# A change to a kernel

A Trainium2 kernel in raw Bass. Each change is traced through the code before it is run; then its result is given, and at the end why.

## The inputs

The reference program's inputs, by name, type and shape:

~~~text
L0_attn_hidden_states: float32 [4, 256, 512]
L0_attn_Wqkv: float32 [512, 544]
L0_attn_Wo: float32 [512, 512]
L0_ffn_qweight_gu: uint32 [64, 2752]
L0_ffn_qzeros_gu: uint32 [4, 344]
L0_ffn_scales_gu: float32 [4, 2752]
L0_ffn_g_idx_gu: int32 [512]
L0_ffn_qweight_down: uint32 [172, 512]
L0_ffn_qzeros_down: uint32 [10, 64]
L0_ffn_scales_down: float32 [10, 512]
L0_ffn_g_idx_down: int32 [1376]
~~~

## The kernel

This version passes the check below. Parts that the changes do not touch are left out, as marked.

~~~python
from contextlib import ExitStack
import numpy as np
import concourse.bass as bass
from concourse import mybir
F32 = mybir.dt.float32
F32R = mybir.dt.float32r
BF16 = mybir.dt.bfloat16
I32 = mybir.dt.int32
U32 = mybir.dt.uint32
ALU = mybir.AluOpType
ACT = mybir.ActivationFunctionType
AX_X = mybir.AxisListType.X
P = 128
EPS = 1e-5
def alibi_slopes(n):
    cp2 = 2 ** int(np.floor(np.log2(n)))
    base = 2.0 ** (-2.0 ** (-(np.log2(cp2) - 3)))
    return [float(np.float32(v)) for v in base ** np.arange(1, n + 1, dtype=np.float64)]
class Steps:
    def __init__(self, eng, sem, base=0):
        self.eng, self.sem, self.base, self.n = eng, sem, base, 0
    def did(self, ins):
        ins.then_inc(self.sem, 1)
        self.n += 1
    def wait(self):
        self.eng.wait_ge(self.sem, self.base + self.n)
def macaron_block(nc, x_in, w_qkv, w_o, qw_gu, qz_gu, sc_gu, gi_gu, qw_d, qz_d, sc_d, gi_d, out):
    B, S, D = x_in.shape
    T = B * S
    HD = (w_qkv.shape[1] - D) // 2
    NH = D // HD
    F = qw_d.shape[0] * 8
    G_GU, G_D = sc_gu.shape[0], sc_d.shape[0]
    TT = T // P
    KT = D // P
    NJ = (F + P - 1) // P
    HALF = 4 * P
    NHALF = T // HALF
    JA = 3
    FA, FB = JA * P, F - JA * P
    NG = NH // 4
    SLOPES = alibi_slopes(NH)
    RC = 2 * F + D
    KC = D + F
    EARLY = 3 * P
    assert (D, HD, S, TT % 4, NHALF) == (512, 16, 2 * P, 0, 2)
    def jw(j):
        return min(P, F - j * P)
    x_tiles = x_in.rearrange("b (t p) d -> (b t) p d", p=P)
    out_tiles = out.rearrange("b (t p) d -> (b t) p d", p=P)
    spill = nc.dram_tensor("gate_up_tail", (P, 2 * KT * 2 * FB), F32, kind="Internal").ap()
    at = [(nc.sbuf_base + 31) // 32 * 32]
    def place(name, shape, dt, size):
        t = nc.alloc_sbuf_tensor_at(name, shape, dt, offset=at[0])
        n = int(np.prod(shape[1:])) * size
        at[0] += (n + 31) // 32 * 32
        return t
    x = place("x", [P, TT, D], F32, 4)
    w_a = place("w_a", [P, 2, KT, 2, FA], F32R, 4)
    w_d = place("w_d", [P, 2, NJ, D], F32R, 4)
    xt_at = at[0]
    xt = place("xt", [P, 2, KT, HALF], F32R, 4)
    xn = place("xn", [P, 2, D], F32, 4)
    ident = place("ident", [P, P], F32, 4)
    dist = place("dist", [P, 3, P], F32, 4)
    pid = place("pid", [P, 4], I32, 4)
    shifts = place("shifts", [P, 1], I32, 4)
    row32 = place("row32", [P, 1], F32, 4)
    headmask = place("headmask", [P, 4], F32, 4)
    hsel = place("hsel", [P, 1], F32, 4)
    stats = place("stats", [P, 4, 6], F32, 4)
    mv = place("mv", [P, TT, 2], F32, 4)
    rstd = place("rstd", [P, TT], F32, 4)
    nwt = place("nwt", [P, 2, 4], F32, 4)
    nmax = place("nmax", [P, 4, 4], F32, 4)
    dq_at = at[0]
    table = place("table", [P, RC], BF16, 2)
    onehot = place("onehot", [P, KC], BF16, 2)
    raw = place("raw", [P, 4, 512], I32, 4)
    wf = place("wf", [P, 2, 512], F32, 4)
    ff_at = at[0] = max(at[0], dq_at + 4 * (KT * (D + 9 * HD) + KT * D + KT * S))
    sil = place("sil", [P, 2, HALF], F32, 4)
    hf = place("hf", [P, 2, HALF], F32, 4)
# ... lines 84 to 94 left out
    at[0] = dq_at
    wqkv = place("wqkv", [P, KT, D + 9 * HD], F32, 4)
    wo = place("wo", [P, KT, D], F32, 4)
    xa = place("xa", [P, KT, S], F32, 4)
    assert at[0] <= ff_at
    at[0] = ff_at
    sc = place("sc", [P, 4, 4 * P], F32, 4)
    at_t = place("at_t", [P, 2, KT, S], F32, 4)
    assert at[0] <= tail_at
    qp = place("qp", [P, 2, NG, S], F32R, 4)
    kp = place("kp", [P, 2, 2, 4, S], F32R, 4)
    vp = place("vp", [P, 2, 2, 4 * (64 + HD)], F32, 4)
    pt = place("pt", [P, 2, 12 * P], F32, 4)
    rden = place("rden", [P, 2, S], F32, 4)
    sums = place("sums", [P, 2, 8], F32, 4)
    inv = place("inv", [P, 2, 8], F32, 4)
    inv16 = place("inv16", [P, 2, 8, HD], F32, 4)
    assert at[0] <= top, (at[0], top)
    assert top <= nc.sbuf_usable_end, (top, nc.sbuf_usable_end)
    ctx = ExitStack()
    with ctx:
        bank = [ctx.enter_context(nc.psum_tensor(f"bank{n}", [P, 512], F32)) for n in range(8)]
        acc = bank[0:4]
        gate_ps, up_ps, z_ps, s_ps = bank[4], bank[5], bank[6], bank[7]
        def sem(name):
            return ctx.enter_context(nc.semaphore(name))
# ... lines 121 to 156 left out
        h_lo = sem("h_lo_ready")
        down_ok = sem("down_done")
        x_upd = sem("x_updated")
        vp_set = sem("v_blocks_set")
        a_xt = sem("attn_xt_ready")
        a_kv = sem("kv_projected")
        a_q = sem("q_projected")
        a_qhi = sem("q_hi_ready")
        a_qlo = sem("q_lo_ready")
        a_khi = sem("k_hi_padded")
        a_klo = sem("k_lo_padded")
        a_vp = sem("v_padded")
        a_s = sem("scores_done")
        a_sb = sem("scores_biased")
        a_max = sem("max_ready")
        a_exp = sem("exp_done")
        a_pt = sem("exp_transposed")
        a_ptc = sem("exp_t_copied")
        a_pv = sem("pv_done")
# ... lines 176 to 183 left out
        NC = 3 * NJ
        LAST = NG * B - 1
        early_gu = slice(0, EARLY)
        strips = vp[:, :, :, :].rearrange("p b k (h n) -> p b k h n", n=64 + HD)
        def tile_no(kind, s, t):
            return {"ffn": 4 * s + t + (8 if s >= 2 else 0), "attn": 8 + 2 * s + t}[kind]
        def chunk(c):
            if c < 2:
                return 0, c
            if c == NC - 1:
                return NJ - 1, 2
            j, kind = divmod(c - 2, 3)
            return (j, 2) if kind == 2 else (j + 1, kind)
        chunk_no = {chunk(c): c for c in range(NC)}
        def w_gu(part, kt, gu, j):
            if j < JA:
                return w_a[:, part, kt, gu, j * P:(j + 1) * P]
            return w_b[:, part, kt, gu, (j - JA) * P:(j - JA) * P + jw(j)]
        def dq_dst(part, c):
            j, kind = chunk(c)
            if kind == 2:
                return w_d[0:jw(j), part, j, :]
            if j < JA:
                return w_a[:, part, 2 * kind:2 * kind + 2, :, j * P:(j + 1) * P]
            return w_b[:, part, 2 * kind:2 * kind + 2, :, (j - JA) * P:(j - JA) * P + jw(j)]
        def chunk_of(buf, c):
            j, kind = chunk(c)
            if kind == 2:
                return buf[0:jw(j), 0:D]
            return buf[:, 0:4 * jw(j)].rearrange("p (k g n) -> p k g n", k=2, g=2)
        def gu_cols(t, cols):
            return t[:, 0:2 * F].rearrange("p (g n) -> p g n", g=2)[:, :, cols]
        @block.sync
        def _(sp):
            def load_raw(c):
                j, kind = chunk(c)
                if c >= 4:
                    sp.wait_ge(dq_mul, c - 3)
                if kind == 2:
                    src = bass.AP(qw_d.tensor, j * (P // 8) * D, [[D, jw(j) // 8], [0, 8], [1, D]])
                    sp.dma_start(raw[0:jw(j), c % 4, :], src).then_inc(raw_in[c % 4], 16)
                    return
                for k in range(2):
                    for g in range(2):
                        row0 = (2 * kind + k) * (P // 8)
                        src = bass.AP(qw_gu.tensor, row0 * 2 * F + g * F + j * P,
                                      [[2 * F, P // 8], [0, 8], [1, jw(j)]])
                        n = (2 * k + g) * jw(j)
                        sp.dma_start(raw[:, c % 4, n:n + jw(j)], src).then_inc(raw_in[c % 4], 16)
            for t in range(4):
                sp.dma_start(x[:, t, :], x_tiles[t]).then_inc(x_in_s[t], 16)
            sp.dma_start(gint[:, D:KC], bass.AP(gi_d.tensor, 0, [[0, P], [1, F]])).then_inc(gi_d_in, 16)
            for c in range(4):
                load_raw(c)
            for t in range(4, TT):
                sp.dma_start(x[:, t, :], x_tiles[t]).then_inc(x_in_s[4], 16)
            for c in range(4, NC):
                load_raw(c)
            sp.wait_ge(w_lo, NC)
            qkv_rows = w_qkv.rearrange("(k p) n -> p k n", p=P)
            sp.dma_start(wqkv[:, :, 0:D], qkv_rows[:, :, 0:D]).then_inc(aw_in, 16)
            sp.dma_start(wqkv[:, :, D + 8 * HD:D + 9 * HD], qkv_rows[:, :, D + HD:D + 2 * HD])\
                .then_inc(aw_in, 16)
            for k in range(KT):
                src = qkv_rows[:, k, D:D + HD].unsqueeze(1).to_broadcast([P, 8, HD])
                sp.dma_start(wqkv[:, k, D:D + 8 * HD].rearrange("p (c n) -> p c n", c=8), src)\
                    .then_inc(aw_in, 16)
            sp.dma_start(wo[:, :, :], w_o.rearrange("(k p) n -> p k n", p=P)).then_inc(aw_in, 16)
            tail = w_b[:, :, :, :, :].bitcast(F32).rearrange("p a k g n -> p (a k g n)")
            sp.dma_start(spill, tail).then_inc(spilled, 16)
            sp.wait_ge(spilled, 16)
            sp.wait_ge(a_pv, LAST + 1)
            sp.wait_ge(a_norm, LAST + 1)
            sp.dma_start(tail, spill).then_inc(refilled, 16)
            sp.wait_ge(refilled, 16)
            for t in range(TT):
                sp.wait_ge(x_upd, TT + t + 1)
                sp.dma_start(out_tiles[t], x[:, t, :]).then_inc(stored, 16)
            sp.wait_ge(stored, 16 * TT)
        @block.gpsimd
        def _(pool):
            st = Steps(pool, pool_step)
            st.did(nc.gpsimd.iota(pid[:, 0:1], [[0, 1]], base=0, channel_multiplier=1))
            nc.gpsimd.memset(zraw[:, :], 0).then_inc(zeroed, 1)
            nc.gpsimd.memset(gu_cols(sraw[0:32, :], slice(EARLY, F)), 0.0).then_inc(zeroed, 1)
            st.did(nc.gpsimd.memset(ident[:, :], 0.0))
            st.did(nc.gpsimd.iota(dist[:, 0, :], [[1, P]], base=0, channel_multiplier=-1,
                                  allow_small_or_imprecise_dtypes=True))
            st.did(nc.gpsimd.iota(dist[:, 1:3, :], [[P, 2], [1, P]], base=-P, channel_multiplier=-1,
                                  allow_small_or_imprecise_dtypes=True))
            st.wait()
            nc.gpsimd.affine_select(out=ident[:, :], in_=ident[:, :], compare_op=ALU.not_equal, fill=1.0,
# ... lines 276 to 298 left out
        def _(act):
            act.wait_ge(zeroed, 1)
            act.dma_start(zraw[96:96 + G_GU, 0:F // 4], qz_gu).then_inc(z_in, 16)
            act.dma_start(zraw[96:96 + G_D, F // 4:RC // 8], qz_d).then_inc(z_in, 16)
            act.dma_start(gint[:, 0:D], bass.AP(gi_gu.tensor, 0, [[0, P], [1, D]])).then_inc(gi_in, 16)
            act.wait_ge(zeroed_a, 2)
            gu3 = sc_gu.rearrange("r (g n) -> r g n", g=2)
            act.dma_start(gu_cols(sraw[0:G_GU, :], early_gu), gu3[:, :, early_gu]).then_inc(sa_in, 16)
            act.dma_start(sraw[0:G_D, 2 * F:RC], sc_d).then_inc(sa_in, 16)
            act.wait_ge(zeroed, 2)
            act.dma_start(gu_cols(sraw[0:G_GU, :], slice(EARLY, F)), gu3[:, :, EARLY:F]).then_inc(sb_in, 16)
            act.wait_ge(z_unpacked, 8)
            nc.scalar.copy(gu_cols(table[96:128, :], early_gu), gu_cols(zint[96:128, :], early_gu))\
                .then_inc(z_tab, 1)
            nc.scalar.copy(table[96:128, 2 * F:RC], zint[96:128, 2 * F:RC]).then_inc(z_tab, 1)
            def xt_high(s, t):
                act.wait_ge(tr_ok, tile_no("ffn", s, t) + 1)
                src = bank[6 + t % 2][:, :].rearrange("p (k n) -> p k n", k=KT)
                nc.scalar.copy(xt[:, 0, :, t * P:(t + 1) * P], src).then_inc(xt_hi, 1)
            def dq_high(c):
                act.wait_ge(dq_mul, c + 1)
                nc.scalar.copy(dq_dst(0, c), chunk_of(wf[:, c % 2, :], c)).then_inc(w_hi, 1)
            def silu(s, j):
                n = NJ * s + j
                act.wait_ge(gate_ok, n + 1)
                if n >= 2:
                    act.wait_ge(h_ok, n - 1)
                nc.scalar.activation(sil[0:jw(j), n % 2, :], gate_ps[0:jw(j), :], ACT.Silu)\
                    .then_inc(sil_ok, 1)
            def h_high(s, j):
                n = NJ * s + j
                act.wait_ge(h_ok, n + 1)
                if n >= 2:
                    act.wait_ge(down_ok, n - 1)
                nc.scalar.copy(hs[0:jw(j), n % 2, 0, :], hf[0:jw(j), n % 2, :]).then_inc(h_hi, 1)
            def x_copy(b):
                for t in range(2):
                    act.wait_ge(tr_ok, tile_no("attn", b, t) + 1)
                    nc.scalar.copy(xa[:, :, t * P:(t + 1) * P],
                                   bank[6 + t][:, :].rearrange("p (k n) -> p k n", k=KT)).then_inc(a_xt, 1)
            def k_high(b):
                act.wait_ge(a_kv, b + 1)
                for h in range(4):
                    nc.scalar.activation(kp[:, b % 2, 0, h, :], bank[6][:, 0:S], ACT.Copy,
                                         scale=headmask[:, h:h + 1]).then_inc(a_khi, 1)
            def q_high(b, i):
                act.wait_ge(a_q, 2 * b + i + 1)
                for g in range(4 * i, 4 * i + 4):
                    src = bank[7 - i][64 * (g % 2):64 * (g % 2) + 64, (g // 2 % 2) * S:(g // 2 % 2 + 1) * S]
                    nc.scalar.activation(qp[0:64, b % 2, g, :], src, ACT.Copy, scale=HD ** -0.5)\
                        .then_inc(a_qhi, 1)
            def scale_rest(r):
                rows = slice(64 - 32 * r, 96 - 32 * r)
                if r == 0:
                    act.wait_ge(sb_in, 16)
                else:
                    act.wait_ge(s_sub, r)
                nc.scalar.copy(gu_cols(table[rows, :], slice(EARLY, F)),
                               gu_cols(sraw[0:32, :], slice(EARLY, F))).then_inc(s_conv, 1)
            for t in range(4):
                xt_high(0, t)
            nc.scalar.copy(gu_cols(table[96:128, :], slice(EARLY, F)),
                           gu_cols(zint[96:128, :], slice(EARLY, F))).then_inc(z_tab, 1)
            scale_rest(0)
            dq_high(0)
# ... lines 364 to 392 left out
            def exps(n):
                act.wait_ge(a_max, n + 1)
                g, u = divmod(n, 3)
                if u == 0 and g >= 2:
                    act.wait_ge(a_inv, g - 1)
                heads, w, first = (4, P, 0) if u == 0 else (2, S, 2 + 2 * u)
                for h in range(heads):
                    r = sc[:, n % 4, h * w:(h + 1) * w]
                    ins = nc.scalar.activation(r, r, ACT.Exp, bias=nmax[:, n % 4, h:h + 1],
                                               accum_out=sums[:, g % 2, first + h:first + h + 1])
                ins.then_inc(a_exp, 1)
            def exp_t(n):
                g, u = divmod(n, 3)
                act.wait_ge(a_pt, n + 1)
                heads = pt[:, g % 2, :].rearrange("p (h n) -> p h n", h=4)
                if u == 0:
                    dst, src = heads[:, :, 0:P], bank[2 + n % 2][:, :].rearrange("p (h n) -> p h n", h=4)
                else:
                    dst = heads[:, 2 * u - 2:2 * u, P:3 * P]
                    src = bank[2 + n % 2][:, :].rearrange("p (h n) -> p h n", h=2)
                nc.scalar.copy(dst, src).then_inc(a_ptc, 1)
            def between(m):
                b, g = divmod(m, NG)
                if b + 1 < B:
                    if g == 1:
                        x_copy(b + 1)
                    if g == 3:
                        k_high(b + 1)
                    if g in (4, 5):
                        q_high(b + 1, g - 4)
                elif g in (4, 5):
                    xt_high(2, 2 * g - 8)
                    xt_high(2, 2 * g - 7)
            def rden_copy(g):
                act.wait_ge(a_pv, g + 1)
                if g >= 2:
                    act.wait_ge(a_norm, g - 1)
                nc.scalar.copy(rden[0:64, g % 2, :], bank[4 + g % 2][0:64, S:2 * S]).then_inc(a_rden, 1)
            for n in range(3):
                exps(n)
# ... lines 433 to 453 left out
        def _(dve):
            st = Steps(dve, dve_step)
            def moments(tiles):
                for t in tiles:
                    st.did(nc.vector.bn_stats(stats[:, t % 4, :], x[:, t, :]))
                st.wait()
                for t in tiles:
                    st.did(nc.vector.bn_aggr(mv[:, t, :], stats[:, t % 4, :]))
            def rstd_seed(half):
                a, u, y = nwt[:, 0, :], nwt[:, 1, :], rstd[:, 4 * half:4 * half + 4]
                st.wait()
                st.did(nc.vector.tensor_scalar(a, mv[:, 4 * half:4 * half + 4, 1], EPS, None, ALU.add))
                st.wait()
                st.did(nc.vector.tensor_scalar(u.bitcast(I32), a.bitcast(I32), 1, None,
                                               ALU.logical_shift_right))
                st.wait()
                st.did(nc.vector.tensor_scalar(y.bitcast(I32), u.bitcast(I32), -1.0, float(0x5f3759df),
                                               ALU.mult, ALU.add))
                st.did(nc.vector.tensor_scalar(a, a, -0.5, None, ALU.mult))
            def rstd_step(half):
                a, u, y = nwt[:, 0, :], nwt[:, 1, :], rstd[:, 4 * half:4 * half + 4]
                st.wait()
                st.did(nc.vector.tensor_tensor(u, y, y, ALU.mult))
                st.wait()
                st.did(nc.vector.tensor_tensor(u, u, a, ALU.mult))
                st.wait()
                st.did(nc.vector.scalar_tensor_tensor(out=y, in0=u, scalar=1.5, in1=y, op0=ALU.add,
                                                      op1=ALU.mult))
            def rstds(half):
                rstd_seed(half)
                for _ in range(3):
                    rstd_step(half)
                st.wait()
            def xn_tile(n, tile):
                if n >= 2:
                    dve.wait_ge(tr_ok, n - 1)
                nc.vector.tensor_scalar(xn[:, n % 2, :], x[:, tile, :], mv[:, tile, 0:1],
                                        rstd[:, tile:tile + 1], ALU.subtract, ALU.mult).then_inc(xn_ok, 1)
            def xt_low(s, t):
                dve.wait_ge(xt_hi, 4 * s + t + 1)
                src = bank[6 + t % 2][:, :].rearrange("p (k n) -> p k n", k=KT)
                nc.vector.tensor_tensor(xt[:, 1, :, t * P:(t + 1) * P], src,
                                        xt[:, 0, :, t * P:(t + 1) * P].bitcast(F32), ALU.subtract)\
                    .then_inc(xt_lo, 1)
            def ffn_xn(s, t):
                xn_tile(tile_no("ffn", s, t), 4 * (s % 2) + t)
            def dequant(c):
                j, kind = chunk(c)
                dve.wait_ge(raw_in[c % 4], sum(16 if chunk(k)[1] == 2 else 64
                                               for k in range(c % 4, c + 1, 4)))
                rows = jw(j) if kind == 2 else P
                flat = raw[0:rows, c % 4, 0:(D if kind == 2 else 4 * jw(j))]
                st.did(nc.vector.tensor_scalar(flat, flat, shifts[0:rows, :], 15,
                                               ALU.logical_shift_right, ALU.bitwise_and))
                if c >= 2:
                    dve.wait_ge(w_lo, c - 1)
# ... lines 510 to 517 left out
            def h_mul(s, j):
                n = NJ * s + j
                dve.wait_ge(up_ok, n + 1)
                dve.wait_ge(sil_ok, n + 1)
                if n >= 2:
                    dve.wait_ge(h_hi, n - 1)
                nc.vector.tensor_tensor(hf[0:jw(j), n % 2, :], sil[0:jw(j), n % 2, :],
                                        up_ps[0:jw(j), :], ALU.mult).then_inc(h_ok, 1)
            def h_low(s, j):
                n = NJ * s + j
                dve.wait_ge(h_hi, n + 1)
                nc.vector.tensor_tensor(hs[0:jw(j), n % 2, 1, :], hf[0:jw(j), n % 2, :],
                                        hs[0:jw(j), n % 2, 0, :].bitcast(F32), ALU.subtract)\
                    .then_inc(h_lo, 1)
            def ffn_out(s, tiles=range(4)):
                dve.wait_ge(down_ok, NJ * (s + 1))
                for t in tiles:
                    r = x[:, 4 * (s % 2) + t, :]
                    nc.vector.scalar_tensor_tensor(out=r, in0=acc[t][:, :], scalar=0.5, in1=r,
                                                   op0=ALU.mult, op1=ALU.add).then_inc(x_upd, 1)
            nc.vector.memset(gu_cols(sraw[0:32, :], early_gu), 0.0).then_inc(zeroed_a, 1)
            nc.vector.memset(sraw[0:32, 2 * F:RC], 0.0).then_inc(zeroed_a, 1)
            dve.wait_ge(pool_step, 1)
            st.did(nc.vector.tensor_scalar(shifts[:, :], pid[:, 0:1], 7, 2, ALU.bitwise_and,
                                           ALU.logical_shift_left))
            st.did(nc.vector.tensor_scalar(pid[:, 1:2], pid[:, 0:1], 31, None, ALU.bitwise_and))
            st.did(nc.vector.tensor_scalar(pid[:, 2:3], pid[:, 0:1], 63, 4, ALU.bitwise_and,
                                           ALU.logical_shift_right))
            st.wait()
            nc.vector.tensor_copy(row32[:, :], pid[:, 1:2]).then_inc(rows_ok, 1)
            st.did(nc.vector.tensor_copy(hsel[:, :], pid[:, 2:3]))
            st.wait()
            for h in range(4):
                st.did(nc.vector.tensor_scalar(headmask[:, h:h + 1], hsel[:, :], float(h), None,
                                               ALU.is_equal))
            for t in range(4):
                dve.wait_ge(x_in_s[t], 16)
                st.did(nc.vector.bn_stats(stats[:, t, :], x[:, t, :]))
            st.wait()
            for t in range(4):
                st.did(nc.vector.bn_aggr(mv[:, t, :], stats[:, t, :]))
            dve.wait_ge(z_in, 32)
            z = zint[96:128, :].rearrange("p (w e) -> p w e", e=8)
            for e in range(8):
                nc.vector.tensor_scalar(z[:, :, e], zraw[96:128, :], 4 * e, 15,
                                        ALU.logical_shift_right, ALU.bitwise_and).then_inc(z_unpacked, 1)
            rstds(0)
            ffn_xn(0, 0)
# ... lines 566 to 580 left out
            for row0 in (64, 32, 0):
                for cols in (lambda t: gu_cols(t, early_gu), lambda t: t[:, 2 * F:RC]):
                    ins = nc.vector.tensor_copy(cols(table[row0:row0 + 32, :]), cols(sraw[0:32, :]))
                    if row0 == 0:
                        ins.then_inc(s_early, 1)
                    else:
                        st.did(ins)
                if row0 > 0:
# ... lines 589 to 597 left out
            def scale_remainder(r):
                dve.wait_ge(s_conv, r + 1)
                rows = slice(64 - 32 * r, 96 - 32 * r)
                cols = gu_cols(sraw[0:32, :], slice(EARLY, F))
                nc.vector.tensor_tensor(cols, cols, gu_cols(table[rows, :], slice(EARLY, F)),
                                        ALU.subtract).then_inc(s_sub, 1)
                dve.wait_ge(s_sub, r + 1)
            scale_remainder(0)
            dve.wait_ge(x_in_s[4], 64)
            for j in range(NJ):
# ... lines 608 to 610 left out
                if j + 1 < NJ:
                    dequant(3 * j + 3)
                else:
                    for t in range(2):
                        xt_low(1, t)
# ... lines 616 to 634 left out
            for j in range(NJ):
# ... lines 636 to 638 left out
                    dve.wait_ge(x_upd, 4)
                    moments(range(4))
                if j == 3:
                    rstds(0)
                    for t in range(2):
                        xn_tile(tile_no("attn", 0, t), t)
            def k_low(b):
                if b == 0:
                    dve.wait_ge(vp_set, 1)
                dve.wait_ge(a_khi, 4 * b + 4)
                for kt in range(2):
                    v4 = bank[6][:, S + kt * HD * 4:S + (kt + 1) * HD * 4].rearrange("p (h n) -> p h n", h=4)
                    nc.vector.tensor_copy(strips[:, b % 2, kt, :, 0:HD], v4).then_inc(a_vp, 1)
                for h in range(4):
                    nc.vector.scalar_tensor_tensor(out=kp[:, b % 2, 1, h, :], in0=bank[6][:, 0:S],
                                                   scalar=headmask[:, h:h + 1],
                                                   in1=kp[:, b % 2, 0, h, :].bitcast(F32),
                                                   op0=ALU.mult, op1=ALU.subtract).then_inc(a_klo, 1)
            def q_low(b, i):
                dve.wait_ge(a_qhi, NG * b + 4 * i + 4)
                for g in range(4 * i, 4 * i + 4):
                    src = bank[7 - i][64 * (g % 2):64 * (g % 2) + 64, (g // 2 % 2) * S:(g // 2 % 2 + 1) * S]
                    nc.vector.scalar_tensor_tensor(out=qp[64:128, b % 2, g, :], in0=src, scalar=HD ** -0.5,
                                                   in1=qp[0:64, b % 2, g, :].bitcast(F32),
                                                   op0=ALU.mult, op1=ALU.subtract).then_inc(a_qlo, 1)
            def attn_out(b, t):
                dve.wait_ge(a_y, 2 * b + t + 1)
                r = x[:, 2 * b + t, :]
                nc.vector.tensor_tensor(r, bank[7 - t][:, :], r, ALU.add).then_inc(a_x, 1)
            k_low(0)
            q_low(0, 0)
            ffn_out(1, range(0, 2))
            def unit(n):
                return (4, P) if n % 3 == 0 else (2, S)
            def biased(n):
                g, u = divmod(n, 3)
# ... lines 675 to 677 left out
                heads, w = unit(n)
                d = dist[:, 0, :] if u == 0 else dist[:, 1:3, :].rearrange("p a b -> p (a b)")
                for h in range(heads):
                    slope = SLOPES[4 * (g % NG) + (h if u == 0 else 2 * u - 2 + h)]
                    ins = nc.vector.scalar_tensor_tensor(
                        out=sc[:, n % 4, h * w:(h + 1) * w], in0=d, scalar=slope,
                        in1=bank[n % 2][:, h * w:(h + 1) * w], op0=ALU.mult, op1=ALU.add)
                ins.then_inc(a_sb, 1)
            def maxima(n):
                heads, w = unit(n)
                dve.wait_ge(a_sb, n + 1)
                nc.vector.tensor_reduce(nmax[:, n % 4, 0:heads],
                                        sc[:, n % 4, :].rearrange("p (h n) -> p h n", h=heads),
                                        AX_X, ALU.max, negate=True).then_inc(a_max, 1)
            def inverses(g):
                dve.wait_ge(a_exp, 3 * g + 3)
                nc.vector.reciprocal(inv[:, g % 2, :], sums[:, g % 2, :]).then_inc(a_inv, 1)
            def inverse_copies(g):
                dve.wait_ge(a_inv, g + 1)
                if g >= 2:
                    dve.wait_ge(a_pv, g - 1)
                nc.vector.tensor_copy(inv16[:, g % 2, :, :],
                                      inv[:, g % 2, :].unsqueeze(2).to_broadcast([P, 8, HD]))\
                    .then_inc(a_inv16, 1)
            def normalise(g):
                o, b = bank[4 + g % 2], g // NG
                dve.wait_ge(a_rden, g + 1)
                r = 64 * (g % 2)
                nc.vector.tensor_tensor(at_t[r:r + 64, b % 2, g % NG // 2, :], o[0:64, 0:S],
                                        rden[0:64, g % 2, :], ALU.mult).then_inc(a_norm, 1)
# ... lines 708 to 720 left out
                        xn_tile(tile_no("attn", b + 2, t), 2 * b + 4 + t)
# ... lines 722 to 752 left out
                xn_tile(tile_no("attn", 1, t), 2 + t)
# ... lines 754 to 796 left out
        def _(pe):
            def transposes(n, ps):
                pe.wait_ge(xn_ok, n + 1)
                for k in range(KT):
                    ins = nc.tensor.transpose(ps[:, k * P:(k + 1) * P], xn[:, n % 2, k * P:(k + 1) * P],
                                              ident[:, :])
                ins.then_inc(tr_ok, 1)
            def ffn_transposes(s, t):
                if t >= 2:
                    pe.wait_ge(xt_lo, 4 * s + t - 1)
                transposes(tile_no("ffn", s, t), bank[6 + t % 2])
            def broadcasts(c):
# ... lines 809 to 816 left out
                for ps, lo, hi in ((z_ps, 96, 128), (s_ps, 0, 96)):
# ... lines 818 to 820 left out
                    else:
                        for k in range(2):
                            kt = 2 * kind + k
                            ins = nc.tensor.matmul(
                                ps[:, 2 * k * jw(j):2 * (k + 1) * jw(j)].rearrange("p (g n) -> p g n", g=2),
                                onehot[lo:hi, kt * P:(kt + 1) * P],
                                gu_cols(table[lo:hi, :], slice(j * P, j * P + jw(j))), start=True, stop=True)
                ins.then_inc(dq_bc, 1)
            PARTS = ((0, 0), (1, 0), (0, 1))
            def gate_up(s, j, gu):
# ... lines 831 to 838 left out
                if n >= 1:
                    pe.wait_ge(*((sil_ok, n) if gu == 0 else (h_ok, n)))
                ps = (gate_ps, up_ps)[gu]
                for k in range(KT):
# ... lines 843 to 845 left out
                    for q, (a, b) in enumerate(PARTS):
                        ins = nc.tensor.matmul(ps[0:jw(j), :], w_gu(a, k, gu, j), xt[:, b, k, :],
                                               start=(k == 0 and q == 0), stop=(k == KT - 1 and q == 2))
                ins.then_inc((gate_ok, up_ok)[gu], 1)
            def down(s, j):
                n = NJ * s + j
                pe.wait_ge(h_hi, n + 1)
                pe.wait_ge(h_lo, n + 1)
                if s == 0:
                    pe.wait_ge(w_hi, chunk_no[j, 2] + 1)
                    pe.wait_ge(w_lo, chunk_no[j, 2] + 1)
                if s in (1, 3) and j == 0:
                    pe.wait_ge(x_upd, 4 * s)
                for t in range(4):
                    for q, (a, b) in enumerate(PARTS):
                        ins = nc.tensor.matmul(acc[t][:, :], hs[0:jw(j), n % 2, a, t * P:(t + 1) * P],
                                               w_d[0:jw(j), b, j, :],
                                               start=(j == 0 and q == 0), stop=(j == NJ - 1 and q == 2))
                ins.then_inc(down_ok, 1)
            def project_k(b):
                pe.wait_ge(a_xt, 2 * b + 2)
                if b == 0:
                    pe.wait_ge(aw_in, 16 * (KT + 3))
                for k in range(KT):
                    nc.tensor.matmul(bank[6][:, 0:S], wqkv[:, k, D:D + 8 * HD], xa[:, k, :], start=(k == 0),
                                     stop=(k == KT - 1))
            def project_v(kt):
                for k in range(KT):
                    v_cols = wqkv[:, k, D + 8 * HD:D + 9 * HD].unsqueeze(1).to_broadcast([P, 4, HD])
                    o = bank[6][:, S + kt * 4 * HD:S + (kt + 1) * 4 * HD].rearrange("p (h n) -> p h n", h=4)
                    ins = nc.tensor.matmul(o, xa[:, k, kt * P:(kt + 1) * P], v_cols,
                                           start=(k == 0), stop=(k == KT - 1))
                if kt == 1:
                    ins.then_inc(a_kv, 1)
            def project_q(b, i, steps):
                if i == 1 and steps[0] == 0:
                    pe.wait_ge(a_klo, 4 * b + 4)
                    pe.wait_ge(a_vp, 2 * b + 2)
                for n in steps:
                    m, k = divmod(n, KT)
                    ins = nc.tensor.matmul(bank[7 - i][:, m * S:(m + 1) * S],
                                           wqkv[:, k, (2 * i + m) * P:(2 * i + m + 1) * P], xa[:, k, :],
                                           start=(k == 0), stop=(k == KT - 1))
                if steps[-1] == 2 * KT - 1:
                    ins.then_inc(a_q, 1)
            def scores(n):
                g, u = divmod(n, 3)
                b = g // NG
                if n < 2:
                    pe.wait_ge(x_upd, 4 + n + 1)
                else:
                    pe.wait_ge(a_sb, n - 1)
                if u == 0:
                    pe.wait_ge(a_qlo, g + 1)
                    if g % NG == 0:
                        pe.wait_ge(a_klo, 4 * b + 4)
                for part in range(2):
                    if u == 0:
                        q, k = qp[:, b % 2, g % NG, 0:P], kp[:, b % 2, part, :, 0:P]
                    else:
                        q, k = qp[:, b % 2, g % NG, P:S], kp[:, b % 2, part, 2 * u - 2:2 * u, :]
                    ins = nc.tensor.matmul(bank[n % 2][:, :].rearrange("p (h n) -> p h n", h=k.shape[1]),
                                           q, k, start=(part == 0), stop=(part == 1))
                ins.then_inc(a_s, 1)
            def exp_transposes(n):
                pe.wait_ge(a_exp, n + 1)
                if n >= 2:
                    pe.wait_ge(a_ptc, n - 1)
                for i in range(4):
                    ins = nc.tensor.transpose(bank[2 + n % 2][:, i * P:(i + 1) * P],
                                              sc[:, n % 4, i * P:(i + 1) * P], ident[:, :])
                ins.then_inc(a_pt, 1)
            def weighted_values(g, heads):
                b = g // NG
                if heads[0] == 0:
                    if g % NG == 0:
                        pe.wait_ge(a_vp, 2 * b + 2)
                    if g >= 2:
                        pe.wait_ge(a_norm, g - 1)
                pe.wait_ge(a_ptc, 3 * g + (3 if heads[-1] >= 2 else 2))
                o = bank[4 + g % 2]
                for h in heads:
                    e = 3 * P * h
                    nc.tensor.matmul(o[0:64, 0:S], vp[:, b % 2, 0, h * 64:(h + 1) * 64], pt[:, g % 2, e:e + S],
                                     start=(h == 0), stop=False, skip_group_check=True)
                    nc.tensor.matmul(o[0:64, P:S], vp[:, b % 2, 1, h * 64:(h + 1) * 64],
                                           pt[:, g % 2, e + S:e + S + P], start=False, stop=(h == 3),
                                           skip_group_check=True)
                if heads[-1] == 3:
                    pe.wait_ge(a_inv16, g + 1)
                    for t in range(2):
                        src = inv16[:, g % 2, 4 * t:4 * t + 4, :].rearrange("p h n -> p (h n)")
                        ins = nc.tensor.transpose(o[0:64, S + t * P:S + (t + 1) * P], src, ident[:, :])
                    ins.then_inc(a_pv, 1)
            def project_out(b, t, steps):
                pe.wait_ge(a_norm, NG * (b + 1))
                for k in steps:
                    ins = nc.tensor.matmul(bank[7 - t][:, :], at_t[:, b % 2, k, t * P:(t + 1) * P],
                                           wo[:, k, :], start=(k == 0), stop=(k == KT - 1))
                if steps[-1] == KT - 1:
                    ins.then_inc(a_y, 1)
            def extra(m, u):
                b, g = divmod(m, NG)
                if b + 1 < B:
                    if g == 0 and u >= 1:
                        if u == 1:
                            pe.wait_ge(a_qlo, NG * (b + 1))
                            if b >= 2:
                                pe.wait_ge(a_x, 2 * (b - 1))
                        transposes(tile_no("attn", b + 1, u - 1), bank[5 + u])
                    if g == 2 and u == 0:
                        project_k(b + 1)
                    if g == 2 and u >= 1:
                        project_v(u - 1)
                    if g in (3, 4):
                        project_q(b + 1, g - 3, (range(0, 2), range(2, 5), range(5, 8))[u])
                elif g in (3, 4) and u >= 1:
                    if g == 3:
                        pe.wait_ge(a_x, 2 * (b - 1))
                    ffn_transposes(2, 2 * (g - 3) + u - 1)
                g0 = 5 if b + 1 < B else 6
                if b >= 1 and g in (g0, g0 + 1):
                    if u == 0:
                        if b + 1 < B:
                            pe.wait_ge(a_qlo, NG * (b + 1) + 4 * (g - 4))
                        else:
                            pe.wait_ge(xt_lo, 12)
                    project_out(b - 1, g - g0, (range(0, 1), range(1, 2), range(2, 4))[u])
            pe.wait_ge(consts, 1)
            for t in range(2):
                ffn_transposes(0, t)
            for t in range(2, 4):
                ffn_transposes(0, t)
            pe.wait_ge(s_early, 2)
            pe.wait_ge(z_tab, 2)
# ... lines 981 to 984 left out
            for j in range(NJ):
# ... lines 986 to 990 left out
                if j + 1 < NJ:
                    broadcasts(3 * j + 4)
                else:
                    pe.wait_ge(dq_mul, NC)
                    ffn_transposes(1, 0)
                    ffn_transposes(1, 1)
                if j >= 1:
                    down(0, j - 1)
            ffn_transposes(1, 2)
            ffn_transposes(1, 3)
            down(0, NJ - 1)
            for j in range(NJ):
                gate_up(1, j, 0)
                if j == 5:
                    for t in range(2):
                        transposes(tile_no("attn", 0, t), bank[6 + t])
                gate_up(1, j, 1)
                if j == NJ - 1:
                    project_k(0)
                    project_v(0)
                    project_v(1)
                    project_q(0, 0, range(2 * KT))
                if j >= 1:
                    down(1, j - 1)
            down(1, NJ - 1)
            pe.wait_ge(consts, 3)
            for n in range(3):
                scores(n)
                if n == 1:
                    project_q(0, 1, range(2 * KT))
            for m in range(LAST + 1):
                for u in range(3):
                    if m < LAST:
                        scores(3 * m + 3 + u)
                    exp_transposes(3 * m + u)
                    if m >= 1:
                        weighted_values(m - 1, (range(0, 2), range(2, 3), range(3, 4))[u])
                    extra(m, u)
            weighted_values(LAST, range(4))
# ... lines 1030 to 1034 left out
            for j in range(1, NJ):
                gate_up(2, j, 0)
                gate_up(2, j, 1)
                if j == NJ - 1:
                    pe.wait_ge(a_x, TT)
                    ffn_transposes(3, 0)
                    ffn_transposes(3, 1)
                down(2, j - 1)
            ffn_transposes(3, 2)
            ffn_transposes(3, 3)
            down(2, NJ - 1)
            for j in range(NJ):
# ... lines 1047 to 1051 left out
_INS = ["L0_attn_hidden_states", "L0_attn_Wqkv", "L0_attn_Wo", "L0_ffn_qweight_gu", "L0_ffn_qzeros_gu",
        "L0_ffn_scales_gu", "L0_ffn_g_idx_gu", "L0_ffn_qweight_down", "L0_ffn_qzeros_down",
        "L0_ffn_scales_down", "L0_ffn_g_idx_down"]
def kernel(**inputs):
# ... lines 1056 to 1059 left out
    for name in _INS:
# ... lines 1061 to 1064 left out
        args.append(nc.dram_tensor(f"in_{name}", a.shape, mybir.dt.from_np(a.dtype), kind="ExternalInput").ap())
    shape = inputs["L0_attn_hidden_states"].shape
    out = nc.dram_tensor("out", shape, F32, kind="ExternalOutput").ap()
# ... lines 1068 to 1071 left out
~~~

## The check

Each version is built for the chip and then run in the instruction-level simulator with its race detector on. The run must end, and the outputs must be finite and agree with the reference within bounds. A version can fail by a data race, a semaphore race, a deadlock, NaN or inf, wrong values, a read of memory that it has not written, or a refusal by the build. The simulator fills memory that was never written with NaN and refuses most reads of bytes that still belong to an earlier tile.

## Change 1, to the kernel above

~~~diff
--- before.py
+++ after.py
@@ -66,7 +66,7 @@
     pid = place("pid", [P, 4], I32, 4)
     shifts = place("shifts", [P, 1], I32, 4)
     row32 = place("row32", [P, 1], F32, 4)
-    headmask = place("headmask", [P, 4], F32, 4)
+    headmask = place("headmask", [P, 2], F32, 4)
     hsel = place("hsel", [P, 1], F32, 4)
     stats = place("stats", [P, 4, 6], F32, 4)
     mv = place("mv", [P, TT, 2], F32, 4)
@@ -101,8 +101,8 @@
     sc = place("sc", [P, 4, 4 * P], F32, 4)
     at_t = place("at_t", [P, 2, KT, S], F32, 4)
     assert at[0] <= tail_at
-    qp = place("qp", [P, 2, NG, S], F32R, 4)
-    kp = place("kp", [P, 2, 2, 4, S], F32R, 4)
+    qp = place("qp", [P, 2, NH // 2, S], F32R, 4)
+    kp = place("kp", [P, 2, 2, S], F32R, 4)
     vp = place("vp", [P, 2, 2, 4 * (64 + HD)], F32, 4)
     pt = place("pt", [P, 2, 12 * P], F32, 4)
     rden = place("rden", [P, 2, S], F32, 4)
@@ -163,6 +163,7 @@
         a_q = sem("q_projected")
         a_qhi = sem("q_hi_ready")
         a_qlo = sem("q_lo_ready")
+        a_qdup = [sem(f"q_rows_repeated{i}") for i in range(2)]
         a_khi = sem("k_hi_padded")
         a_klo = sem("k_lo_padded")
         a_vp = sem("v_padded")
@@ -195,6 +196,8 @@
             j, kind = divmod(c - 2, 3)
             return (j, 2) if kind == 2 else (j + 1, kind)
         chunk_no = {chunk(c): c for c in range(NC)}
+        def q_splits(b, i):
+            return 4 * (2 * b + i + 1)
         def w_gu(part, kt, gu, j):
             if j < JA:
                 return w_a[:, part, kt, gu, j * P:(j + 1) * P]
@@ -252,6 +255,13 @@
             tail = w_b[:, :, :, :, :].bitcast(F32).rearrange("p a k g n -> p (a k g n)")
             sp.dma_start(spill, tail).then_inc(spilled, 16)
             sp.wait_ge(spilled, 16)
+            for b in range(B):
+                for i in range(2):
+                    sp.wait_ge(a_qlo, q_splits(b, i))
+                    if b >= 1:
+                        sp.wait_ge(a_qdup[i], 16 * b)
+                    rows = qp[:, b % 2, 8 * i:8 * i + 8, :].bitcast(F32)
+                    sp.dma_start(rows[64:128], rows[0:64]).then_inc(a_qdup[i], 16)
             sp.wait_ge(a_pv, LAST + 1)
             sp.wait_ge(a_norm, LAST + 1)
             sp.dma_start(tail, spill).then_inc(refilled, 16)
@@ -338,15 +348,15 @@
                                    bank[6 + t][:, :].rearrange("p (k n) -> p k n", k=KT)).then_inc(a_xt, 1)
             def k_high(b):
                 act.wait_ge(a_kv, b + 1)
-                for h in range(4):
-                    nc.scalar.activation(kp[:, b % 2, 0, h, :], bank[6][:, 0:S], ACT.Copy,
-                                         scale=headmask[:, h:h + 1]).then_inc(a_khi, 1)
+                for h in range(2):
+                    nc.scalar.activation(kp[0:64, b % 2, h, :], bank[6][0:64, 0:S], ACT.Copy,
+                                         scale=headmask[0:64, h:h + 1]).then_inc(a_khi, 1)
             def q_high(b, i):
                 act.wait_ge(a_q, 2 * b + i + 1)
-                for g in range(4 * i, 4 * i + 4):
-                    src = bank[7 - i][64 * (g % 2):64 * (g % 2) + 64, (g // 2 % 2) * S:(g // 2 % 2 + 1) * S]
-                    nc.scalar.activation(qp[0:64, b % 2, g, :], src, ACT.Copy, scale=HD ** -0.5)\
-                        .then_inc(a_qhi, 1)
+                for n in range(4):
+                    src = bank[7 - i][32 * n:32 * n + 32, :].rearrange("p (m s) -> p m s", m=2)
+                    nc.scalar.activation(qp[0:32, b % 2, 8 * i + n:8 * i + 8:4, :], src, ACT.Copy,
+                                         scale=HD ** -0.5).then_inc(a_qhi, 1)
             def scale_rest(r):
                 rows = slice(64 - 32 * r, 96 - 32 * r)
                 if r == 0:
@@ -541,13 +551,13 @@
             st.did(nc.vector.tensor_scalar(shifts[:, :], pid[:, 0:1], 7, 2, ALU.bitwise_and,
                                            ALU.logical_shift_left))
             st.did(nc.vector.tensor_scalar(pid[:, 1:2], pid[:, 0:1], 31, None, ALU.bitwise_and))
-            st.did(nc.vector.tensor_scalar(pid[:, 2:3], pid[:, 0:1], 63, 4, ALU.bitwise_and,
+            st.did(nc.vector.tensor_scalar(pid[:, 2:3], pid[:, 0:1], 31, 4, ALU.bitwise_and,
                                            ALU.logical_shift_right))
             st.wait()
             nc.vector.tensor_copy(row32[:, :], pid[:, 1:2]).then_inc(rows_ok, 1)
             st.did(nc.vector.tensor_copy(hsel[:, :], pid[:, 2:3]))
             st.wait()
-            for h in range(4):
+            for h in range(2):
                 st.did(nc.vector.tensor_scalar(headmask[:, h:h + 1], hsel[:, :], float(h), None,
                                                ALU.is_equal))
             for t in range(4):
@@ -645,21 +655,22 @@
             def k_low(b):
                 if b == 0:
                     dve.wait_ge(vp_set, 1)
-                dve.wait_ge(a_khi, 4 * b + 4)
+                dve.wait_ge(a_khi, 2 * b + 2)
                 for kt in range(2):
                     v4 = bank[6][:, S + kt * HD * 4:S + (kt + 1) * HD * 4].rearrange("p (h n) -> p h n", h=4)
                     nc.vector.tensor_copy(strips[:, b % 2, kt, :, 0:HD], v4).then_inc(a_vp, 1)
-                for h in range(4):
-                    nc.vector.scalar_tensor_tensor(out=kp[:, b % 2, 1, h, :], in0=bank[6][:, 0:S],
-                                                   scalar=headmask[:, h:h + 1],
-                                                   in1=kp[:, b % 2, 0, h, :].bitcast(F32),
+                for h in range(2):
+                    nc.vector.scalar_tensor_tensor(out=kp[64:128, b % 2, h, :], in0=bank[6][64:128, 0:S],
+                                                   scalar=headmask[64:128, h:h + 1],
+                                                   in1=kp[0:64, b % 2, h, :].bitcast(F32),
                                                    op0=ALU.mult, op1=ALU.subtract).then_inc(a_klo, 1)
             def q_low(b, i):
-                dve.wait_ge(a_qhi, NG * b + 4 * i + 4)
-                for g in range(4 * i, 4 * i + 4):
-                    src = bank[7 - i][64 * (g % 2):64 * (g % 2) + 64, (g // 2 % 2) * S:(g // 2 % 2 + 1) * S]
-                    nc.vector.scalar_tensor_tensor(out=qp[64:128, b % 2, g, :], in0=src, scalar=HD ** -0.5,
-                                                   in1=qp[0:64, b % 2, g, :].bitcast(F32),
+                dve.wait_ge(a_qhi, q_splits(b, i))
+                for n in range(4):
+                    src = bank[7 - i][32 * n:32 * n + 32, :].rearrange("p (m s) -> p m s", m=2)
+                    pairs = slice(8 * i + n, 8 * i + 8, 4)
+                    nc.vector.scalar_tensor_tensor(out=qp[32:64, b % 2, pairs, :], in0=src, scalar=HD ** -0.5,
+                                                   in1=qp[0:32, b % 2, pairs, :].bitcast(F32),
                                                    op0=ALU.mult, op1=ALU.subtract).then_inc(a_qlo, 1)
             def attn_out(b, t):
                 dve.wait_ge(a_y, 2 * b + t + 1)
@@ -879,7 +890,7 @@
                     ins.then_inc(a_kv, 1)
             def project_q(b, i, steps):
                 if i == 1 and steps[0] == 0:
-                    pe.wait_ge(a_klo, 4 * b + 4)
+                    pe.wait_ge(a_klo, 2 * b + 2)
                     pe.wait_ge(a_vp, 2 * b + 2)
                 for n in steps:
                     m, k = divmod(n, KT)
@@ -895,17 +906,21 @@
                     pe.wait_ge(x_upd, 4 + n + 1)
                 else:
                     pe.wait_ge(a_sb, n - 1)
+                if u == 0 and g % 4 == 0:
+                    pe.wait_ge(a_qdup[g // 4 % 2], 16 * (b + 1))
+                    if g % NG == 0:
+                        pe.wait_ge(a_qlo, q_splits(b, 0))
+                        pe.wait_ge(a_klo, 2 * b + 2)
+                pair = 2 * (g % NG)
                 if u == 0:
-                    pe.wait_ge(a_qlo, g + 1)
-                    if g % NG == 0:
-                        pe.wait_ge(a_klo, 4 * b + 4)
-                for part in range(2):
-                    if u == 0:
-                        q, k = qp[:, b % 2, g % NG, 0:P], kp[:, b % 2, part, :, 0:P]
-                    else:
-                        q, k = qp[:, b % 2, g % NG, P:S], kp[:, b % 2, part, 2 * u - 2:2 * u, :]
-                    ins = nc.tensor.matmul(bank[n % 2][:, :].rearrange("p (h n) -> p h n", h=k.shape[1]),
-                                           q, k, start=(part == 0), stop=(part == 1))
+                    for n2 in range(2):
+                        ins = nc.tensor.matmul(
+                            bank[n % 2][:, n2 * S:(n2 + 1) * S].rearrange("p (h n) -> p h n", h=2),
+                            qp[:, b % 2, pair + n2, 0:P], kp[:, b % 2, :, 0:P], start=True, stop=True)
+                else:
+                    ins = nc.tensor.matmul(bank[n % 2][:, :].rearrange("p (h n) -> p h n", h=2),
+                                           qp[:, b % 2, pair + u - 1, P:S], kp[:, b % 2, :, :],
+                                           start=True, stop=True)
                 ins.then_inc(a_s, 1)
             def exp_transposes(n):
                 pe.wait_ge(a_exp, n + 1)
@@ -947,27 +962,31 @@
             def extra(m, u):
                 b, g = divmod(m, NG)
                 if b + 1 < B:
-                    if g == 0 and u >= 1:
-                        if u == 1:
-                            pe.wait_ge(a_qlo, NG * (b + 1))
+                    for t in {1: range(0, 1), 2: range(1, 2)}[u] if g == 0 and u >= 1 and b >= 1 \
+                            else range(2) if g == 0 and u == 2 else ():
+                        if t == 0:
+                            pe.wait_ge(a_qlo, q_splits(b, 1))
                             if b >= 2:
                                 pe.wait_ge(a_x, 2 * (b - 1))
-                        transposes(tile_no("attn", b + 1, u - 1), bank[5 + u])
+                        transposes(tile_no("attn", b + 1, t), bank[6 + t])
                     if g == 2 and u == 0:
                         project_k(b + 1)
                     if g == 2 and u >= 1:
                         project_v(u - 1)
                     if g in (3, 4):
                         project_q(b + 1, g - 3, (range(0, 2), range(2, 5), range(5, 8))[u])
-                elif g in (3, 4) and u >= 1:
-                    if g == 3:
+                elif g == 3 and u >= 1:
+                    if u == 1:
                         pe.wait_ge(a_x, 2 * (b - 1))
-                    ffn_transposes(2, 2 * (g - 3) + u - 1)
+                    ffn_transposes(2, u - 1)
+                elif g == 4 and u == 2:
+                    ffn_transposes(2, 2)
+                    ffn_transposes(2, 3)
                 g0 = 5 if b + 1 < B else 6
                 if b >= 1 and g in (g0, g0 + 1):
                     if u == 0:
                         if b + 1 < B:
-                            pe.wait_ge(a_qlo, NG * (b + 1) + 4 * (g - 4))
+                            pe.wait_ge(a_qlo, q_splits(b + 1, g - 5))
                         else:
                             pe.wait_ge(xt_lo, 12)
                     project_out(b - 1, g - g0, (range(0, 1), range(1, 2), range(2, 4))[u])
@@ -1014,10 +1033,9 @@
                     down(1, j - 1)
             down(1, NJ - 1)
             pe.wait_ge(consts, 3)
+            project_q(0, 1, range(2 * KT))
             for n in range(3):
                 scores(n)
-                if n == 1:
-                    project_q(0, 1, range(2 * KT))
             for m in range(LAST + 1):
                 for u in range(3):
                     if m < LAST:
~~~

### Trace

1. Hunks in order.
   - `headmask` goes from [P,4] to [P,2].
   - `qp` becomes [P,2,NH//2,S]; `kp` becomes [P,2,2,S].
   - New semaphores `a_qdup[0..1]` and new function `q_splits`.
   - SP: a new loop of 2·B DMAs copies `qp` rows 0:64 to 64:128, and increments `a_qdup`.
   - ScalarE: `k_high` writes `kp[0:64]` twice (`a_khi`); `q_high` writes `qp[0:32]` in four strided pieces (`a_qhi`).
   - VectorE: `pid` column 2 is masked with 31, and two head masks are made. `k_low` writes `kp[64:128]` (`a_klo`); `q_low` writes `qp[32:64]` (`a_qlo`).
   - TensorE: `project_q` waits for a new `a_klo` count. `scores` uses one matmul per pair of heads or per unit. `extra` moves transposes on bank 6. `project_q(0, 1, ...)` moves ahead of the first `scores`.

2. Space. The asserts give D=512 and HD=16, so NH=32 and NG=8; NHALF=2 gives T=1024 and B=4. `qp` was 2·8·256·4 = 16384 bytes per partition and is 32768 now. `kp` was 16384 and is 4096. Growth is 4096 bytes. `headmask` is padded to 32 bytes either way. The lines that set `top` are left out, so the total cannot be formed, and no verdict rests on it.

3. Does the pair index name the right heads? `bank[7 - i]` holds in column half m the query columns (2i+m)·128 onward. Rows 32n..32n+31 are heads 2p and 2p+1 with p = 8i+4m+n. `slice(8*i+n, 8*i+8, 4)` gives 8i+n and 8i+n+4, which are m=0 and m=1. For i=1, n=3 it gives 11 and 15. Source and destination are both [32,2,256]. The indices agree.

4. Does the contraction still give q·k? The rows of `qp` are high 0:32, low 32:64, then a copy of both. The K weight columns repeat K eight times over 128 rows. The mask is (pid & 31) >> 4, hence 0 for rows 0..15 and 1 for rows 16..31 of each 32. `kp[0:64]` is masked high, and `kp[64:128]` is masked K minus high. The sum is (qh+ql)(kh+kl) per head. At u=0 the two matmuls each write 256 columns, heads in order; at u=1,2 `pair + u - 1` picks the right pair. Two `start=True` matmuls in one bank use disjoint columns and accumulate nothing afterwards, so clearing the bits is harmless, as the Trainium skill's PSUM page explains. Arithmetic is sound.

5. Is the DMA ordered? `q_low` increments `a_qlo` four times per (b,i), so the totals are 4, 8, 12, ..., 32 for b=3, i=1, matching `4 * (2 * b + i + 1)`. VectorE has waited for the same total of `a_qhi`. So rows 0:64 are complete at issue. `sp.wait_ge(a_qdup[i], 16 * b)` keeps one DMA per semaphore in flight. `scores` waits for 16·(b+1) on index `g // 4 % 2`, which is i. At g=0, 4 and 28 this gives (0,16), (1,16), (1,64). The overwrite of slot b%2 follows `a_q` for block b, whose projection follows the scores of block b−2 on TensorE. This is closed.

6. Can the new waits form a cycle? The moved `project_q(0, 1)` needs `a_klo` 2 and `a_vp` 2, from `k_low(0)`, which precedes `q_low(0, 0)` and needs no scores. `scores(0)` needs `a_qdup[0]`, whose DMA needs `a_qlo` 4 from `q_low(0, 0)`. SP reaches its loop after the spill, before waiting on `a_pv`. No cycle appears in the printed lines.

7. Transposes in `extra`. At b=0, g=0 both are issued at u=2; at b≥1 one each at u=1 and u=2, in banks 6 and 7 as before. The wait is `q_splits(b, 1)` = 8(b+1), the old `NG * (b + 1)`. In the last block `ffn_transposes(2, 2)` moves from u=1 to u=2 of g=4, beside (2,3), which was already there. `project_out` waits for 8(b+1)+4 at g=5, as before. `biased` and `between` are partly left out, but the printed waits show no new dependency.

8. Operand starts. `q_high` reads PSUM from 0, 32, 64 or 96 and writes SBUF at 0. `q_low` takes in0 from PSUM, an immediate scalar, and one SBUF input at partition 0; with one SBUF input there is nothing to compare. `k_high` takes PSUM rows 0:64 and `headmask[0:64]`, both starting at 0.

9. `k_low` differs. Its `scalar_tensor_tensor` has `in0=bank[6][64:128, 0:S]` in PSUM, `scalar=headmask[64:128, h:h + 1]` in SBUF from partition 64, and `in1=kp[0:64, b % 2, h, :]` in SBUF from partition 0. Could the PSUM in0 exempt it? The Trainium skill's page "VectorE: DVE Perf Modes" says the compiler back end compares the start partitions of the SBUF inputs of `scalar_tensor_tensor`, the pointer scalar included, and refuses with NCC_IBIR297 when they differ. The exemption there is for a pointer scalar in PSUM; `headmask` is placed in SBUF. The starts are 64 and 0, so the rule is broken. Before the change both operands started at partition 0.

10. The instruction is emitted for every b and both h, independent of schedule, so the refusal would come before any simulation. The counts, indices and DMA order hold in the printed lines. The forecast is that the build refuses the kernel over the `k_low` operands.

Verdict before the run: the build refuses it (chance of passing: 13 in 100).

### Result

The version passed the check.

## Why change 1 passed

A near version failed with a semaphore race:

~~~text
SemaphoreRace: PE (I-4837) waits for semaphore $152 q_rows_repeated >= 48, which can be met by SP (I-247) (incremented it to 48) and also by SP (I-249) (incremented it to 64): on hardware the wait may pass after either.
~~~

From that version to this one:

~~~diff
--- before.py
+++ after.py
@@ -164,5 +164,5 @@
         a_qhi = sem("q_hi_ready")
         a_qlo = sem("q_lo_ready")
-        a_qdup = sem("q_rows_repeated")
+        a_qdup = [sem(f"q_rows_repeated{i}") for i in range(2)]
         a_khi = sem("k_hi_padded")
         a_klo = sem("k_lo_padded")
@@ -259,6 +259,8 @@
                 for i in range(2):
                     sp.wait_ge(a_qlo, q_splits(b, i))
+                    if b >= 1:
+                        sp.wait_ge(a_qdup[i], 16 * b)
                     rows = qp[:, b % 2, 8 * i:8 * i + 8, :].bitcast(F32)
-                    sp.dma_start(rows[64:128], rows[0:64]).then_inc(a_qdup, 16)
+                    sp.dma_start(rows[64:128], rows[0:64]).then_inc(a_qdup[i], 16)
             sp.wait_ge(a_pv, LAST + 1)
             sp.wait_ge(a_norm, LAST + 1)
@@ -906,5 +908,5 @@
                     pe.wait_ge(a_sb, n - 1)
                 if u == 0 and g % 4 == 0:
-                    pe.wait_ge(a_qdup, 16 * (g // 4 + 1))
+                    pe.wait_ge(a_qdup[g // 4 % 2], 16 * (b + 1))
                     if g % NG == 0:
                         pe.wait_ge(a_qlo, q_splits(b, 0))
~~~

The place most likely to break is the count on the row-copy semaphore. In the near version both copies of a block incremented one `a_qdup`, and `scores` waited for `16 * (g // 4 + 1)`. At g=8 that is 48, for the third copy (b=1, i=0). `project_q(1, 1)` is issued at m=4, before that wait at m=7, so the fourth copy can also be in flight, and nothing made SP wait for the third to land before issuing the fourth. The message names exactly this: SP (I-247) to 48 or SP (I-249) to 64. The Trainium skill's DMA page gives the rule: two DMAs in flight on one semaphore can fill each other's count.

Here `a_qdup[i]` separates the halves, and `sp.wait_ge(a_qdup[i], 16 * b)` orders successive copies of one half. The PE wait is `16 * (b + 1)`. The next copy on the same semaphore needs `a_qlo` from block b+1. Its projection is issued later on PE: `scores` for g=0 of block b comes at m=8b-1 (before the m loop for b=0), `project_q(b + 1, 0)` at m=8b+3; g=4 comes at m=8b+3, `project_q(b + 1, 1)` at m=8b+4. So no later increment can meet an earlier wait.

On a chip. No chip run of this version is shown, and a pass in the simulator leaves that open.

The trace in hindsight. Step 9 went wrong. It read `scalar=headmask[64:128, h:h + 1]` against `in1=kp[0:64, b % 2, h, :]` under the page's NCC_IBIR297 sentence and forecast a refusal. The version built and ran, so the page's sentence and this result disagree; why is not shown. `in0` is in PSUM: the same page's hang clause needs two SBUF tensor inputs, and here there is only one besides the pointer scalar, so that hazard does not apply. The passing version still has these operands.

Step 10 repeats the error. Step 5 closes the semaphore with "one DMA per semaphore in flight". That does answer the near version's fault: each next copy is issued after SP has waited for the count before it, so its increment is ordered after those that the PE wait counts. The order of `scores` and `project_q` in the m loop also puts it after the PE wait. The space figures of step 2 recount correctly.

To carry over. When DMAs that may be in flight together signal one reader, check for each wait that every increment it does not count is ordered after the wait or after the increments it counts: separate semaphores with a wait before reusing each, or the reader's wait ahead of whatever releases the next one. A documented compiler refusal is weaker evidence than a certain one when the passing kernel already holds operands that it names, here the `tensor_tensor` of `scale_remainder` on `sraw[0:32]` and `table[rows]`.
